# Convolution, online-trained residual MLP, local attention and bidirectional scan

A Trainium2 kernel in raw Bass, and a series of changes to it. Each change is traced through the code, then its result is given.

Each engine runs its own instruction stream, and named semaphores order them. After the first convolution and normalisation, a loop of `NS` = 16 trips trains a two-layer residual MLP. The tensor engine computes the forward pass, the transposes and the gradients, the scalar engine applies table functions and copies PSUM out, and Pool multiplies weights by `keep_e` and `keep_d` into `qe` and `q10`. The momenta stay in PSUM banks 0 to 3, where `mom_scale` scales them and `gradient` accumulates onto them; `updated` and `updated_w10` add them to the kept weights. The trained weights are then applied to the queries, and local attention and a scan follow.

## The inputs

The reference program's inputs, by name, type and shape:

~~~text
x: float32 [8, 16, 16, 64]
L0_conv_weight: float32 [144, 16, 16]
L0_conv_bias: float32 [16, 16]
L0_conv_gamma: float32 [16]
L0_conv_beta: float32 [16]
L0_conv_alpha: float32 [1]
L1_conv_Wq: float32 [64, 64]
L1_conv_Wk: float32 [64, 64]
L1_conv_Wv: float32 [64, 64]
L1_conv_w_lr: float32 [64]
L1_conv_w_forget: float32 [64]
L1_conv_w_eta: float32 [64]
L1_conv_w1_0: float32 [64, 128]
L1_conv_w2_0: float32 [128, 64]
L1_conv_w1_1: float32 [64, 128]
L1_conv_w2_1: float32 [128, 64]
L2_conv_W_qkv: float32 [192, 64]
L3_conv_in_w: float32 [64, 192]
L3_conv_in_b: float32 [192]
L3_conv_out_w: float32 [64, 64]
L3_conv_out_b: float32 [64]
L3_conv_gamma: float32 [64]
L3_conv_beta: float32 [64]
~~~

## The kernel

This version passes the check below. Parts that the changes do not touch are left out, as marked.

~~~python
from contextlib import ExitStack
import numpy as np
import concourse.bass as bass
from concourse import mybir
F32 = mybir.dt.float32
BF16 = mybir.dt.bfloat16
ALU = mybir.AluOpType
ACT = mybir.ActivationFunctionType
AX_X = mybir.AxisListType.X
B, H, W, C = 8, 16, 16, 64
BH, J = 2, 4
HW = H * W
POS = J * HW
NT = 2 * POS
P = 128
E1 = 128
NS = H
TOK = B * W
NK = 9
PADW = H + 6
NHD = 8
BANK = 512
GEPS = 1e-5
GC = 0.044715
GS = float(np.sqrt(2.0 / np.pi))
EXP_PARTS = ((0, 4), (4, NK))
NORM_BANK = (7, 7, 5)
UP_BANKS = ((0, 1, 3, 7), (0, 1, 2, 3))
POOL_SET = {"zero": 1, "inv512": 2, "xpad": 3, "bd": 5, "kv": 7, "scan": 11}
MOMENTUM = ((0, BANK // 2), (0, 0), (2, BANK // 2), (2, 0))
GRAD_SCALE = 2.0 / (W * C)
MAX_LR = 0.1
CONST_COLS = {}
def _const_layout():
    at = 0
    for name, width in (("ident", P), ("pair_half", P), ("sum16", P), ("ones64", P), ("dup64", P),
                        ("center", C), ("center_t", P), ("half_sel", 2 * P), ("tok_sel", J * P), ("gate_scale", 2),
                        ("eps", 1), ("head_sum", 2 * 32)):
        CONST_COLS[name] = (at, at + width)
        at += width
    return at
NCONST = _const_layout()
PARAM_COLS = {}
# ... lines 44 to 52 left out
NPARAM = _param_layout()
def conv_attn_scan_kernel(nc, xs_d, band_d, const_d, param_d, out_d):
    ctx = ExitStack()
    with ctx:
        def sb(name, shape):
            return ctx.enter_context(nc.sbuf_tensor(name, shape, F32))
        sems = {}
        def sem(name):
            if name not in sems:
                sems[name] = ctx.enter_context(nc.semaphore(name))
            return sems[name]
        ps = ctx.enter_context(nc.psum_tensor("ps", [P, 8, BANK], F32))
        psf = ps[:, :, :].rearrange("p b n -> p (b n)")
        const = sb("const_sb", [P, NCONST])
        param = sb("param_sb", [P, NPARAM])
        def cst(name, rows=P):
            a, b = CONST_COLS[name]
            return const[0:rows, a:b]
        def par(name):
            a, b = PARAM_COLS[name]
            return param[:, a:b]
# ... lines 74 to 170 left out
        def momentum(m, pairs=slice(0, 2)):
            bank, col = MOMENTUM[m]
            return ps[:, bank + pairs.start:bank + pairs.stop, col:col + BANK // 2]
        def two_banks(buf):
            return buf.rearrange("p (b n) -> p b n", b=2)
        th1 = ps[:, 4, P:2 * P]
        def acc_half(i):
            return slice(i * POS // 2, (i + 1) * POS // 2)
        ROW = W * (H + 1)
# ... lines 180 to 201 left out
        NWC = 4
        def seq_w(buf, lo, hi):
            return buf[:, :].rearrange("p (b w s) -> p b s w", w=W, s=H + 1)[:, lo:hi, 1:H + 1, :]
        def seq_b(buf, n):
            return buf[:, :].rearrange("p (w h s) -> p s h w", w=W, h=H)[:, 1 + 2 * n:3 + 2 * n]
        def seqs_b(buf, wc):
            n = W // NWC * H * (B + 1)
            return buf[:, wc * n:(wc + 1) * n]
        def bhw(ap, n=B):
            return ap.rearrange("p (b h w) -> p b h w", b=n, h=H)
        def shifted(buf, n):
            dy, dx = 3 * (n // 3), 3 * (n % 3)
            return buf[:, :, dy:dy + H, dx:dx + W]
        block = ctx.enter_context(nc.Block())
        @block.sync
        def _(sp):
            sp.dma_start(xs[:, :, :], xs_d).then_inc(sem("x_in"), 16)
            sp.dma_start(const[:, :], const_d).then_inc(sem("const_in"), 16)
            sp.dma_start(band[:, :], band_d).then_inc(sem("band_in"), 16)
            sp.dma_start(param[:, :], param_d).then_inc(sem("param_in"), 16)
# ... lines 222 to 226 left out
        def _(pool):
            pool.memset(zero[:, :], 0.0).then_inc(sem("pool_set"), 1)
            pool.memset(inv512[:, :], 1.0 / 512.0).then_inc(sem("pool_set"), 1)
            pool.memset(xpad[:, :, :, :], 0.0).then_inc(sem("pool_set"), 1)
            pool.memset(k_all[:, :], 0.0).then_inc(sem("pool_set"), 1)
            pool.memset(v_neg[:, :], 0.0).then_inc(sem("pool_set"), 1)
            pool.memset(kpad[:, :, :, :], 0.0).then_inc(sem("pool_set"), 1)
            pool.memset(vpad[:, :, :, :], 0.0).then_inc(sem("pool_set"), 1)
            pool.wait_ge(sem("coef_ready"), 1)
            pool.sem_inc(sem("pool_past"), 1)
            with pool.Fori(0, NS) as t:
                def kept_part(m, new):
                    pool.wait_ge(sem(new), t + 1)
                    pool.sem_inc(sem("pool_past"), 1)
                    pool.tensor_tensor(qe[:, m, :].rearrange("p (b d) -> p b d", b=8),
                                       we[:, m, :].rearrange("p (b d) -> p b d", b=8),
                                       keep_e[:, bass.ts(t, 8)].unsqueeze(2).broadcast_to([P, 8, C]),
                                       ALU.mult).then_inc(sem("kept_" + new), 1)
                def slope_factor(i, squared, ready, done):
                    pool.wait_ge(sem(squared), t + 1)
                    pool.sem_inc(sem("pool_past"), 1)
                    pool.tensor_scalar(z_e[:, i, :], z_sq[:, i, :], 6.0 * GC * GS, 2.0 * GS, ALU.mult, ALU.add).then_inc(sem("pool_link"), 1)
                    pool.wait_ge(sem(ready), t + 1)
                    pool.wait_ge(sem("pool_link"), 5 * t + 3 * i + 1)
                    pool.tensor_tensor(z_f[:, i, :], z_e[:, i, :], act_u[:, i, :], ALU.mult).then_inc(sem("pool_link"), 1)
                    pool.wait_ge(sem("pool_link"), 5 * t + 3 * i + 2)
                    pool.sem_inc(sem("pool_past"), 1)
                    pool.tensor_scalar(z_g[:, i, :], z_f[:, i, :], -1.0, None, ALU.add).then_inc(sem(done), 1)
                kept_part(1, "w11_new")
                pool.wait_ge(sem("w10_new"), 2 * t + 2)
                pool.sem_inc(sem("pool_past"), 1)
                pool.tensor_tensor(q10[:, :].rearrange("p (j e) -> p j e", j=J), w10[:, :].rearrange("p (j e) -> p j e", j=J),
                                   keep_d[:, bass.ts(t, J)].unsqueeze(2).broadcast_to([P, J, E1]),
                                   ALU.mult).then_inc(sem("kept_w10_new"), 1)
                slope_factor(0, "z0_sq", "u0_ready", "factor0")
                pool.wait_ge(sem("tanh0"), t + 1)
# ... lines 263 to 271 left out
            def separators(buf, length):
                pool.memset(buf[:, :].rearrange("p (n s) -> p n s", s=length + 1)[:, :, 0], 0.0).then_inc(sem("pool_set"), 1)
# ... lines 274 to 286 left out
            def scan_input(n):
                pool.wait_ge(sem("silu"), n + 1)
                pool.wait_ge(sem("lam_ready"), 2 * n + 2)
                pool.tensor_tensor(seq_w(inp, 2 * n, 2 * n + 2), bhw(rest)[:, 2 * n:2 * n + 2], bhw(silu)[:, 2 * n:2 * n + 2],
                                   ALU.mult).then_inc(sem("inp_ready"), 1)
            def both_along_h(n):
                cols = slice(2 * n * ROW, 2 * (n + 1) * ROW)
                pool.wait_ge(sem("scan_w"), n + 1)
                pool.tensor_tensor(sw[:, cols], sw[:, cols], rw[:, cols], ALU.add).then_inc(sem("pool_sum"), 1)
# ... lines 296 to 307 left out
        def _(act):
            act.preload_act_table_set("sqrt_and_others")
            act.wait_ge(sem("x_in"), 16)
            act.activation(sq[:, :, :], xs[:, :, :], ACT.Square).then_inc(sem("sq0"), 1)
            act.wait_ge(sem("const_in"), 16)
            act.wait_ge(sem("gvar0"), 1)
            act.activation(gst[:, 3, :], gst[:, 2, :], ACT.Sqrt, bias=cst("eps")).then_inc(sem("gstd0"), 1)
# ... lines 315 to 332 left out
            act.wait_ge(sem("kq_done"), 1)
            act.activation(sq[:, :, :], ps[:, 2:4, :], ACT.Square).then_inc(sem("kq_sq"), 1)
            act.preload_act_table_set("sqrt_and_others")
            act.activation(kraw[:, :], psf[:, 2 * BANK:4 * BANK], ACT.Copy).then_inc(sem("kraw"), 1)
            act.wait_ge(sem("kq_sum"), 1)
            act.activation(k_inv[:, :], ps[:, 0, 0:2 * J * BH], ACT.Sqrt).then_inc(sem("kq_norm"), 1)
            act.wait_ge(sem("kq_done"), 2)
            act.activation(sq[:, :, :], ps[:, 4:6, :], ACT.Square).then_inc(sem("kq_sq"), 1)
            act.wait_ge(sem("pool_set"), POOL_SET["bd"])
            act.wait_ge(sem("v_done"), 1)
            for b2 in range(BH):
                act.activation(v_neg[:, :].rearrange("p (t j g w) -> p g t j w", t=NS, j=J, g=BH)[64 * b2:64 * b2 + 64, b2],
                               psf[64 * b2:64 * b2 + 64, 6 * BANK:8 * BANK].rearrange("p (j t w) -> p t j w", j=J, t=NS),
                               ACT.Copy, scale=-1.0).then_inc(sem("v_ready"), 1)
            act.activation(qraw[:, :], psf[:, 4 * BANK:6 * BANK], ACT.Copy).then_inc(sem("qraw"), 1)
            act.wait_ge(sem("kq_sum"), 2)
            act.activation(q_inv[:, :], ps[:, 0, 2 * J * BH:4 * J * BH], ACT.Sqrt).then_inc(sem("kq_norm"), 1)
            act.preload_act_table_set("gelu_apprx_tanh_and_others")
            act.wait_ge(sem("kbd_ready"), 1)
            act.activation(k_now[:, :], k_all[:, 0:P], ACT.Copy).then_inc(sem("k_now"), 1)
            with act.Fori(0, NS) as t:
                def hidden(i, done, ready, squared):
                    act.wait_ge(sem(done), t + 1)
                    act.activation(act_u[:, i, :], ps[:, 4, P * i:P * i + P], ACT.Gelu_apprx_tanh).then_inc(sem(ready), 1)
                    act.activation(z_sq[:, i, :], ps[:, 4, P * i:P * i + P], ACT.Square).then_inc(sem(squared), 1)
                def tanh(i, out, y, th):
                    act.wait_ge(sem(y), t + 1)
                    act.activation(out, z_y[:, i, :], ACT.Tanh, scale=GS * GC).then_inc(sem(th), 1)
                def turned(m, tp, cp, scale=1.0):
                    act.wait_ge(sem(tp), t + 1)
                    act.activation(wd[:, m, :], ps[:, 6, :], ACT.Copy, scale=scale).then_inc(sem(cp), 1)
                def evicted(out, bank, col, done, ready):
                    act.wait_ge(sem(done), t + 1)
                    act.activation(out, ps[:, bank, col:col + P], ACT.Copy).then_inc(sem(ready), 1)
                hidden(0, "z0_done", "u0_ready", "z0_sq")
                turned(1, "w11_tp", "w11_d")
# ... lines 369 to 384 left out
            act.wait_ge(sem("wm_tp"), 1)
            act.activation(w10m[:, :], ps[:, 6, 0:E1], ACT.Copy, scale=1.0 / B).then_inc(sem("wm_ready"), 1)
            for i in range(2):
                for n in range(4):
                    act.wait_ge(sem("zf_done"), 4 * i + n + 1)
                    act.activation(uf[:, n * BANK:(n + 1) * BANK], ps[:, UP_BANKS[i][n], :], ACT.Gelu_apprx_tanh).then_inc(sem("uf_ready"), 1)
                if i == 0:
                    act.wait_ge(sem("wm_tp"), 2)
                    act.activation(w11m[:, :], ps[:, 6, 0:E1], ACT.Copy).then_inc(sem("wm_ready"), 1)
            act.wait_ge(sem("nvar"), 2)
            act.activation(nsm[:, 2, :], nsm[:, 1, :], ACT.Sqrt, bias=cst("eps")).then_inc(sem("nstd"), 1)
# ... lines 396 to 403 left out
            def spread_heads(n, slot):
                if n >= 2:
                    act.wait_ge(sem("att_tp"), n - 1)
                act.activation(attx[n % 2][:, :].rearrange("p (h d) -> p h d", d=C // NHD),
                               psf[:, 6 * BANK + slot * P:6 * BANK + (slot + 1) * P].unsqueeze(2).broadcast_to([P, P, C // NHD]),
                               ACT.Copy).then_inc(sem("attx_ready"), 1)
# ... lines 410 to 438 left out
            def root(q):
                act.wait_ge(sem("yvar"), 2 * q + 2)
                act.activation(yv[:, q * B:(q + 1) * B], yv[:, q * B:(q + 1) * B], ACT.Sqrt, scale=1.0 / C, bias=cst("eps"))\
                   .then_inc(sem("ystd"), 1)
# ... lines 443 to 450 left out
        def _(dve):
            linked = [0]
            def link(ins):
                linked[0] += 1
                ins.then_inc(sem("dve_link"), 1)
                dve.wait_ge(sem("dve_link"), linked[0])
# ... lines 457 to 461 left out
            def group_cols(row):
                return gst[:, row, :].rearrange("p (b g) -> p b g", b=B).unsqueeze(3).broadcast_to([P, B, C // 2, 2])
            def inner(q):
                return xpad[:, q, :, 1:C + 1].rearrange("p b (g k) -> p b g k", k=2)
            dve.wait_ge(sem("pool_set"), POOL_SET["xpad"])
            def less_mean(q):
                return dve.tensor_tensor(inner(q), xs[:, q, :].rearrange("p (b g k) -> p b g k", b=B, k=2), group_cols(0), ALU.subtract)
# ... lines 469 to 502 left out
            def group_norm(n):
                for j in (2, 3, 0, 1) if n == 2 else range(J):
                    if n == 2 and j == 0:
                        dve.wait_ge(sem("x3_ready"), 1)
                    src = xc
                    if n == 0:
                        if j == 0:
                            dve.wait_ge(sem("x1_tp"), 1)
                        if j == 2:
                            dve.wait_ge(sem("x1_ready"), 1)
                        src = psf[:, 2 * BANK:4 * BANK]
                    dve.bn_stats(nst[:, j, :], src[:, j * HW:(j + 1) * HW]).then_inc(sem("bn_part"), 1)
                if n == 0:
                    dve.wait_ge(sem("x1_ready"), 2)
                dve.wait_ge(sem("bn_part"), J * (n + 1))
                for j in range(J):
                    last = dve.bn_aggr(nmv[:, j, :], nst[:, j, :])
                link(last)
                link(dve.tensor_tensor(nsm[:, 4, :], nmv[:, :, 0], nmv[:, :, 0], ALU.mult))
                dve.tensor_copy(nsm[:, 6, :], nmv[:, :, 0])
                dve.tensor_tensor(nsm[:, 7, :], nsm[:, 4, :], nmv[:, :, 1], ALU.add).then_inc(sem("npart"), 1)
                dve.wait_ge(sem("ngroup"), n + 1)
                link(dve.tensor_copy(nsm[:, 0:2, :], ps[:, NORM_BANK[n], 0:2 * J].rearrange("p (s j) -> p s j", s=2)))
                link(dve.tensor_tensor(nsm[:, 3, :], nsm[:, 0, :], nsm[:, 0, :], ALU.mult))
                dve.tensor_tensor(nsm[:, 1, :], nsm[:, 1, :], nsm[:, 3, :], ALU.subtract).then_inc(sem("nvar"), 1)
                dve.wait_ge(sem("nstd"), n + 1)
                link(dve.reciprocal(nsm[:, 5, :], nsm[:, 2, :]))
                for j in range(J):
                    dve.tensor_scalar(xn[:, j * HW:(j + 1) * HW], xc[:, j * HW:(j + 1) * HW], nsm[:, 0, j:j + 1],
                                      nsm[:, 5, j:j + 1], ALU.subtract, ALU.mult).then_inc(sem("xn_ready"), 1)
            group_norm(0)
            for m, new in ((1, "w11_new"), (0, "w20_new"), (2, "w21_new")):
                w_or_kept = qe if m == 2 else we
                dve.tensor_copy(w_or_kept[:, m, :].rearrange("p (b d) -> p b d", b=8),
                                par("mats_e")[:, m * C:(m + 1) * C].unsqueeze(1).broadcast_to([P, 8, C]))\
                   .then_inc(sem("kept_" + new if m == 2 else new), 1)
            dve.tensor_copy(w10[:, :].rearrange("p (j e) -> p j e", j=J), par("w1_0").unsqueeze(1).broadcast_to([P, J, E1]))\
               .then_inc(sem("w10_new"), 2)
            dve.wait_ge(sem("gate_sig"), 1)
            link(dve.tensor_reduce(gsum[:, :], gates[:, :].rearrange("p (n w) -> p n w", w=W), AX_X, ALU.add))
            dve.tensor_scalar(vals[:, :], gsum[:, :], cst("gate_scale", 6)[:, 0:1], cst("gate_scale", 6)[:, 1:2], ALU.mult, ALU.add)\
               .then_inc(sem("vals"), 1)
            dve.wait_ge(sem("kq_norm"), 1)
            link(dve.tensor_scalar(k_inv[:, :], k_inv[:, :], 1e-12, None, ALU.max))
            link(dve.reciprocal(k_inv[:, :], k_inv[:, :]))
            dve.tensor_copy(nrm[:, :].rearrange("p (n c) -> p n c", c=C),
                            k_inv[:, :].unsqueeze(2).broadcast_to([P, 2 * J * BH, C])).then_inc(sem("k_spread"), 1)
            dve.wait_ge(sem("pool_set"), POOL_SET["bd"])
            dve.wait_ge(sem("kraw"), 1)
            dve.wait_ge(sem("inv_tp"), 1)
            for b2 in range(BH):
                s = slice(64 * b2, 64 * b2 + 64)
                last = dve.tensor_tensor(kbd[:, :].rearrange("p (t j g w) -> p g t j w", t=NS, j=J, g=BH)[s, b2],
                                         kraw[s, :].rearrange("p (j t w) -> p t j w", j=J, t=NS),
                                         psf[s, 2 * BANK:4 * BANK].rearrange("p (j t w) -> p t j w", j=J, t=NS), ALU.mult)
            last.then_inc(sem("kbd_ready"), 1)
            dve.wait_ge(sem("coef_ps"), 1)
            for i, buf in ((0, eta_e), (1, keep_e)):
                dve.tensor_copy(buf[:, :].rearrange("p (t j g) -> p g j t", t=NS, j=J),
                                ps[:, 1, 128 * i:128 * i + 128].rearrange("p (g j t) -> p g j t", g=BH, j=J))
            for i, buf in ((0, eta_d), (1, keep_d)):
                dve.tensor_copy(buf[:, :].rearrange("p (t j) -> p j t", t=NS),
                                ps[:, 1, 256 + 64 * i:320 + 64 * i].rearrange("p (j t) -> p j t", j=J))
            dve.tensor_copy(lrn[:, :], ps[:, 1, 384:384 + NS]).then_inc(sem("coef_ready"), 1)
            dve.wait_ge(sem("kq_norm"), 2)
            link(dve.tensor_scalar(q_inv[:, :], q_inv[:, :], 1e-12, None, ALU.max))
            link(dve.reciprocal(q_inv[:, :], q_inv[:, :]))
            dve.tensor_copy(hf[:, :].rearrange("p (n c) -> p n c", c=C),
                            q_inv[:, :].unsqueeze(2).broadcast_to([P, 2 * J * BH, C])).then_inc(sem("q_spread"), 1)
            dve.wait_ge(sem("coef_ready"), 1)
            for grad in ("g21", "m_zero"):
                dve.wait_ge(sem(grad), 1)
            def updated(m, new, grad, count):
                dve.wait_ge(sem(grad), count)
                dve.wait_ge(sem("kept_" + new), count)
                dve.tensor_tensor(two_banks(we[:, m, :]), momentum(m), two_banks(qe[:, m, :]), ALU.add).then_inc(sem(new), 1)
            def updated_w10(half, count):
                dve.wait_ge(sem("g10"), count)
                dve.wait_ge(sem("kept_w10_new"), count)
                cols = slice(half * BANK // 2, (half + 1) * BANK // 2)
                dve.tensor_tensor(w10[:, cols], momentum(3, slice(half, half + 1)), q10[:, cols], ALU.add).then_inc(sem("w10_new"), 1)
            with dve.Fori(0, NS) as t:
                def mom_scale(m):
                    v = momentum(m)
                    if m < 3:
                        v = v.rearrange("p b (i d) -> p b i d", d=C)
                        eta = eta_e[:, bass.ts(t, 8)].rearrange("p (b i) -> p b i", b=2).unsqueeze(3).broadcast_to([P, 2, 4, C])
                    else:
                        v = v.rearrange("p b (i e) -> p b i e", e=E1)
                        eta = eta_d[:, bass.ts(t, J)].rearrange("p (b i) -> p b i", b=2).unsqueeze(3).broadcast_to([P, 2, 2, E1])
                    dve.tensor_tensor(v, v, eta, ALU.mult).then_inc(sem("scaled"), 1)
                def arg(i, squared, y):
                    dve.wait_ge(sem(squared), t + 1)
                    dve.scalar_tensor_tensor(z_y[:, i, :], z_sq[:, i, :], 1.0 / GC, ps[:, 4, P * i:P * i + P], ALU.add, ALU.mult)\
                       .then_inc(sem(y), 1)
                arg(0, "z0_sq", "y0")
                updated(2, "w21_new", "g21", t + 1)
                mom_scale(1)
                mom_scale(2)
                arg(1, "z1_sq", "y1")
                mom_scale(3)
                dve.wait_ge(sem("factor1"), t + 1)
# ... lines 605 to 608 left out
                dve.scalar_tensor_tensor(dz1[:, :], z_p[:, 1, :], -2.0, ps[:, 5, 2 * P:3 * P], ALU.add, ALU.mult).then_inc(sem("dz1_ready"), 1)
                mom_scale(0)
                dve.wait_ge(sem("tok_raw"), t + 1)
                dve.wait_ge(sem("du0_done"), t + 1)
                dve.scalar_tensor_tensor(dz0_tok[:, :], tok_raw[:, 2, :], -2.0, ps[:, 5, 3 * P:4 * P], ALU.add, ALU.mult)\
                   .then_inc(sem("dz0_ready"), 1)
                updated_w10(0, t + 1)
                updated_w10(1, t + 1)
                updated(1, "w11_new", "g20", t + 1)
                updated(0, "w20_new", "g20", t + 1)
            updated(2, "w21_new", "g21", NS + 1)
            dve.wait_ge(sem("qraw"), 1)
            dve.wait_ge(sem("inv_tp"), 2)
            dve.tensor_tensor(qt[:, :], qraw[:, :], psf[:, 4 * BANK:6 * BANK], ALU.mult).then_inc(sem("qt_ready"), 1)
            dve.wait_ge(sem("w11_new"), NS + 1)
            dve.wait_ge(sem("w20_new"), NS + 1)
            link(dve.tensor_reduce(wms[:, 0:2, :], we[:, 0:2, :].rearrange("p m (b d) -> p m d b", b=8), AX_X, ALU.add))
            dve.tensor_scalar(w11s[:, :, :], wms[:, 1, :].unsqueeze(1).broadcast_to([P, 2, C]), 1.0 / B, None, ALU.mult)
            dve.tensor_scalar(wme[:, 0, :], wms[:, 0, :], 1.0 / B, None, ALU.mult).then_inc(sem("wm_sum"), 1)
            dve.wait_ge(sem("w21_new"), NS + 1)
# ... lines 629 to 636 left out
            group_norm(1)
            dve.tensor_scalar(wout[0:C, :], par("out_w")[0:C, 0:C], par("ln_gamma")[0:C], None, ALU.mult).then_inc(sem("wout"), 1)
            dve.wait_ge(sem("pool_set"), POOL_SET["kv"] - 1)
            dve.wait_ge(sem("aqkv_done"), 1)
# ... lines 641 to 643 left out
            def gate_chunk(wc):
                n = W // NWC
                dve.wait_ge(sem("og_ready"), 4)
                dve.wait_ge(sem("sum_done"), wc + 1)
                dve.tensor_tensor(bhw(tot)[:, :, :, wc * n:(wc + 1) * n],
                                  ps[:, 4 + wc, :].rearrange("p (b w h) -> p b h w", b=B, w=n),
                                  bhw(og[:, :])[:, :, :, wc * n:(wc + 1) * n], ALU.mult).then_inc(sem("tot_ready"), 1)
# ... lines 651 to 657 left out
            for first, end in EXP_PARTS:
                dve.tensor_tensor(att[:, first:end, :], scores[:, first:end, :],
                                  mx[:, :].unsqueeze(1).broadcast_to([P, end - first, P]), ALU.subtract).then_inc(sem("sub_ready"), 1)
            dve.wait_ge(sem("av_ready"), 1)
            def att_cols_of(n):
                return psf[:, n % 3 * 2 * BANK:(n % 3 + 1) * 2 * BANK]
# ... lines 664 to 671 left out
            def add_even(n):
                dve.wait_ge(sem("pv_ready"), n + 1)
                if n > 4:
                    dve.wait_ge(sem("even_sum"), n // 2 - 2)
                dve.tensor_tensor(acc[:, :], acc[:, :], prod[3], ALU.add).then_inc(sem("even_sum"), 1)
# ... lines 677 to 700 left out
            dve.tensor_tensor(xrow[:, :, :, :].rearrange("p q j (g c) -> p (q j g) c", c=C),
                              psf[:, 6 * BANK:8 * BANK].rearrange("p (n c) -> p n c", c=C),
                              bout[:, :].unsqueeze(1).broadcast_to([P, 16, C]), ALU.add).then_inc(sem("xrow_ready"), 1)
            def silu_chunk(n):
                cols = slice(n * BANK, (n + 1) * BANK)
                dve.wait_ge(sem("sig_ready"), n + 1)
                dve.scalar_tensor_tensor(silu[:, cols], ps[:, 4 + n, :], par("scan_b")[:, 1:2], sig_i[:, cols], ALU.add, ALU.mult)\
                   .then_inc(sem("silu"), 1)
            def scan_along_h(n):
                rows = slice(2 * n * ROW, 2 * (n + 1) * ROW)
                dve.wait_ge(sem("lam_ready"), 2 * n + 1)
                dve.wait_ge(sem("inp_ready"), n + 1)
                dve.tensor_tensor_scan(sw[:, rows], lam[:, rows], inp[:, rows], 0.0, ALU.mult, ALU.add)
                dve.tensor_tensor_scan(rw[:, rows][:, ::-1], lam[:, rows][:, ::-1], inp[:, rows][:, ::-1], 0.0, ALU.mult, ALU.add)\
                   .then_inc(sem("scan_w"), 1)
# ... lines 716 to 731 left out
            for q in range(2):
# ... lines 733 to 739 left out
                pr = psf[:, 2 * q * BANK:(2 * q + 2) * BANK].rearrange("p (g j s c) -> p s g j c", g=BH, j=J, s=2)[:, 1]
                rstd = yv[:, q * B:(q + 1) * B].rearrange("p (g j) -> p g j", g=BH).unsqueeze(3).broadcast_to([P, BH, J, C])
                dve.tensor_tensor(o, pr, rstd, ALU.mult).then_inc(sem("scaled_out"), 1)
            dve.wait_ge(sem("scaled_out"), 2)
            dve.tensor_tensor(xo[:, 1], xo[:, 1], xrow[:, 1], ALU.add).then_inc(sem("xo_last"), 1)
        @block.tensor
        def _(pe):
            def keep_warm(bank, n):
                for _ in range(n):
                    pe.matmul(ps[:, bank, :], zero_bf[:, 0:P], zero_bf[:, :], start=True, stop=True)
            def fill(bank, col, n, times=1):
                for _ in range(times):
                    pe.matmul(ps[:, bank, col:col + n], zero_bf[:, 0:P], zero_bf[:, 0:n], start=True, stop=True, skip_group_check=True)
            pe.wait_ge(sem("pool_set"), POOL_SET["zero"])
            keep_warm(0, 7)
            pe.wait_ge(sem("pool_set"), POOL_SET["inv512"])
            pe.wait_ge(sem("x_in"), 16)
            for q in range(2):
                pe.matmul(ps[:, 0, :], inv512[:, :], xs[:, q, :], start=(q == 0), stop=(q == 1))
# ... lines 759 to 763 left out
            pe.wait_ge(sem("band_in"), 16)
            pe.wait_ge(sem("const_in"), 16)
            for m in range(2):
                for q in range(2):
# ... lines 768 to 785 left out
            def norm_group(n):
                pe.wait_ge(sem("npart"), n + 1)
                pe.matmul(ps[:, NORM_BANK[n], 0:2 * J], cst("pair_half"), nsm[:, 6:8, :].rearrange("p s j -> p (s j)"), start=True, stop=True)\
                  .then_inc(sem("ngroup"), 1)
# ... lines 790 to 792 left out
            def normalised(n, half):
                pe.wait_ge(sem("xn_ready"), n * J + (half + 1) * J // 2)
            def project(bank, w, src, norm=None):
                for n in range(2):
                    if norm is not None:
                        normalised(norm, n)
                    mm = pe.matmul(ps[:, bank + n, :], w, src[:, n * BANK:(n + 1) * BANK], start=True, stop=True)
                return mm
            for n in range(2):
                normalised(0, n)
                mm = pe.matmul(ps[0:6, n, :], par("gates"), xn[:, n * BANK:(n + 1) * BANK], start=True, stop=True)
            mm.then_inc(sem("gate_done"), 1)
            project(2, par("wk"), xn).then_inc(sem("kq_done"), 1)
            project(4, par("wq"), xn).then_inc(sem("kq_done"), 1)
            pe.wait_ge(sem("gate_sig"), 1)
            def square_sums(col, rows=range(2 * J)):
                for i in rows:
                    mm = pe.matmul(ps[:, 0, col + BH * i:col + BH * i + BH], sq[:, i // J, (i % J) * P:(i % J + 1) * P],
                                   cst("ones64")[:, 0:P:64], start=True, stop=True)
                return mm
            def turn_all(at, src):
                for i in range(2 * J):
                    mm = pe.transpose(psf[:, at * BANK + i * P:at * BANK + (i + 1) * P], src[:, i * P:(i + 1) * P], ident)
                return mm
            pe.wait_ge(sem("kq_sq"), 1)
            square_sums(0).then_inc(sem("kq_sum"), 1)
            project(6, par("wv"), xn).then_inc(sem("v_done"), 1)
            pe.wait_ge(sem("kraw"), 1)
            pe.wait_ge(sem("k_spread"), 1)
            turn_all(2, nrm).then_inc(sem("inv_tp"), 1)
            pe.wait_ge(sem("kq_sq"), 2)
            pe.wait_ge(sem("kq_norm"), 1)
            for part in range(4):
                fill(0, 64, BANK - 64)
                mm = square_sums(2 * J * BH, range(2 * part, 2 * part + 2))
            mm.then_inc(sem("kq_sum"), 1)
            pe.wait_ge(sem("vals"), 1)
            for i, gate in ((0, 2), (1, 1)):
                for b2 in range(BH):
                    r = 3 * b2 + gate
                    pe.matmul(ps[:, 1, 128 * i + 64 * b2:128 * i + 64 * b2 + 64], const[0:6, r:r + 1].broadcast_to([6, P]),
                              vals[:, :], start=True, stop=True)
                pe.matmul(ps[:, 1, 256 + 64 * i:320 + 64 * i], cst("half_sel", 6)[:, i * P:(i + 1) * P], vals[:, :], start=True, stop=True)
            for j in range(J):
                mm = pe.matmul(ps[:, 1, 384:384 + NS], cst("tok_sel", 6)[:, j * P:(j + 1) * P], vals[:, j * NS:(j + 1) * NS],
                               start=(j == 0), stop=(j == J - 1))
            mm.then_inc(sem("coef_ps"), 1)
            pe.wait_ge(sem("v_ready"), 2)
            pe.wait_ge(sem("qraw"), 1)
            keep_warm(6, 3)
            pe.wait_ge(sem("kbd_ready"), 1)
            for bank in (2, 3):
                mm = pe.matmul(ps[:, bank, :], zero_bf[:, 0:P], zero_bf[:, :], start=True, stop=True)
            mm.then_inc(sem("g21"), 1)
            pe.wait_ge(sem("kq_norm"), 2)
            pe.wait_ge(sem("coef_ready"), 1)
            for bank in (0, 1):
                mm = pe.matmul(ps[:, bank, :], zero_bf[:, 0:P], zero_bf[:, :], start=True, stop=True)
            mm.then_inc(sem("m_zero"), 1)
            pe.wait_ge(sem("pool_set"), POOL_SET["bd"])
            with pe.Fori(0, NS) as t:
                def by_halves(bank, col, w, x, pairs=range(J)):
                    for j in pairs:
                        for h in range(2):
                            mm = pe.matmul(ps[64 * h:64 * h + 64, bank, col + 32 * j:col + 32 * j + 32],
                                           w[:, P * j + 64 * h:P * j + 64 * h + 64], x[:, 32 * j:32 * j + 32], start=True, stop=True)
                    return mm
                def by_image(bank, col, w, x):
                    for j in range(J):
                        for g in range(BH):
                            n = 32 * j + W * g
                            mm = pe.matmul(ps[64 * g:64 * g + 64, bank, col + n:col + n + W], w[:, P * j + 64 * g:P * j + 64 * g + 64],
                                           x[:, n:n + W], start=False, stop=True, skip_group_check=True)
                    return mm
                def begin(bank, col, x):
                    pe.matmul(ps[:, bank, col:col + P], ident, x, start=True, stop=False, skip_group_check=True)
                def turn(bank, col, x):
                    return pe.transpose(ps[:, bank, col:col + P], x, ident)
                def turn_weights(m):
                    for j in range(J):
                        mm = turn(6, P * j, we[:, m, P * j:P * j + P])
                    return mm
                def gradient(m, j, left, right):
                    bank, col = MOMENTUM[m]
                    col += P * (j % 2)
                    return pe.matmul(ps[:, bank + j // 2, col:col + P], left[32 * j:32 * j + 32, :], right[32 * j:32 * j + 32, :],
                                     start=False, stop=False, skip_group_check=True)
                pe.wait_ge(sem("k_now"), t + 1)
                pe.wait_ge(sem("w10_new"), 2 * t + 1)
                by_halves(4, 0, w10, k_now, (0, 1))
                pe.wait_ge(sem("w10_new"), 2 * t + 2)
                by_halves(4, 0, w10, k_now, (2, 3)).then_inc(sem("z0_done"), 1)
                pe.wait_ge(sem("w11_new"), t + 1)
                turn_weights(1).then_inc(sem("w11_tp"), 1)
                begin(5, 0, k_now[:, :])
                turn(7, 3 * P, k_now[:, :])
                pe.wait_ge(sem("w20_new"), t + 1)
                pe.wait_ge(sem("u0_ready"), t + 1)
                by_image(5, 0, we[:, 0, :], act_u[:, 0, :]).then_inc(sem("h1_ps"), 1)
                turn(7, 0, act_u[:, 0, :])
                pe.wait_ge(sem("w11_d"), t + 1)
                pe.wait_ge(sem("w21_new"), t + 1)
                turn_weights(2).then_inc(sem("w21_tp"), 1)
                pe.wait_ge(sem("y0"), t + 1)
                pe.wait_ge(sem("h1_ready"), t + 1)
                by_halves(4, P, wd[:, 1, :], h1bd).then_inc(sem("z1_done"), 1)
                turn(7, P, h1bd[:, :])
                begin(5, P, v_neg[:, bass.ts(t, P)])
                pe.matmul(ps[:, 5, P:2 * P], ident, h1bd[:, :], start=False, stop=False, skip_group_check=True)
                pe.wait_ge(sem("u1_ready"), t + 1)
                by_image(5, P, we[:, 2, :], act_u[:, 1, :]).then_inc(sem("h2_ps"), 1)
                pe.wait_ge(sem("w21_d"), t + 1)
                turn_weights(0).then_inc(sem("w20_tp"), 1)
                pe.wait_ge(sem("r_ready"), t + 1)
                by_halves(5, 2 * P, wd[:, 2, :], rbd).then_inc(sem("du1_done"), 1)
                turn(7, 2 * P, rbd[:, :]).then_inc(sem("lr_tp"), 1)
                pe.wait_ge(sem("slope1"), t + 1)
                begin(4, 3 * P, rbd[:, :])
                pe.wait_ge(sem("dz1_ready"), t + 1)
                by_image(4, 3 * P, we[:, 1, :], dz1).then_inc(sem("dh1_ps"), 1)
                pe.wait_ge(sem("tok_lr"), t + 1)
                turn(7, 0, act_u[:, 1, :])
                turn(7, P, dz1[:, :])
                pe.wait_ge(sem("slope0"), t + 1)
                turn(7, 2 * P, z_p[:, 0, :]).then_inc(sem("raw_tp"), 1)
                pe.wait_ge(sem("w20_d"), t + 1)
                pe.wait_ge(sem("dh1_ready"), t + 1)
                for j in range(J):
                    mm = pe.matmul(ps[32 * j:32 * j + 32, 5, 3 * P:4 * P], dhbd[:, 32 * j:32 * j + 32], wd[:, 0, P * j:P * j + P],
                                   start=True, stop=True)
                mm.then_inc(sem("du0_done"), 1)
                turn(6, 0, dhbd[:, :]).then_inc(sem("dh1_tp"), 1)
                u0_lr, h1_lr, r_lr, k_lr = (tok_lr[:, i, :] for i in range(4))
                u1_raw, dz1_raw = tok_raw[:, 0, :], tok_raw[:, 1, :]
                pe.wait_ge(sem("tok_raw"), t + 1)
                pe.wait_ge(sem("scaled"), 4 * t + 4)
                gradient(1, 0, dz1_raw, h1_lr)
                gradient(1, 2, dz1_raw, h1_lr)
                gradient(2, 1, u1_raw, r_lr)
                gradient(2, 3, u1_raw, r_lr).then_inc(sem("pe_round"), 1)
                pe.wait_ge(sem("pe_round"), 2 * t + 1)
                gradient(1, 1, dz1_raw, h1_lr)
                gradient(1, 3, dz1_raw, h1_lr).then_inc(sem("g11"), 1)
                gradient(2, 0, u1_raw, r_lr)
                gradient(2, 2, u1_raw, r_lr).then_inc(sem("g21"), 1)
                pe.wait_ge(sem("dz0_ready"), t + 1)
                pe.wait_ge(sem("dh_tok"), t + 1)
                gradient(3, 0, k_lr, dz0_tok)
                gradient(3, 2, k_lr, dz0_tok)
                gradient(0, 1, u0_lr, dh_tok)
                gradient(0, 3, u0_lr, dh_tok).then_inc(sem("pe_round"), 1)
                pe.wait_ge(sem("pe_round"), 2 * t + 2)
                gradient(3, 1, k_lr, dz0_tok)
                gradient(3, 3, k_lr, dz0_tok).then_inc(sem("g10"), 1)
                gradient(0, 0, u0_lr, dh_tok)
                gradient(0, 2, u0_lr, dh_tok).then_inc(sem("g20"), 1)
            pe.wait_ge(sem("w10_new"), 2 * NS + 2)
            for j in range(J):
                mm = pe.matmul(ps[:, 6, 0:E1], cst("dup64"), w10[:, j * E1:(j + 1) * E1], start=(j == 0), stop=(j == J - 1))
            mm.then_inc(sem("wm_tp"), 1)
            pe.wait_ge(sem("q_spread"), 1)
# ... lines 954 to 956 left out
            def up(w, src, i):
                for n in range(4):
                    bh, half = n // 2, n % 2
                    if i:
                        pe.wait_ge(sem("uf_ready"), 4 * i)
                    pe.matmul(ps[:, UP_BANKS[i][n], :], w[64 * bh:64 * bh + 64, :], src[64 * bh:64 * bh + 64, half * BANK:(half + 1) * BANK],
                              start=True, stop=True).then_inc(sem("zf_done"), 1)
            def down(w, bank, i):
                for n in range(4):
                    bh, half = n // 2, n % 2
                    pe.wait_ge(sem("uf_ready"), 4 * i + n + 1)
                    mm = pe.matmul(ps[64 * bh:64 * bh + 64, bank + half, :], w, uf[:, n * BANK:(n + 1) * BANK], start=True, stop=True)
                mm.then_inc(sem("hf_done"), 1)
            pe.wait_ge(sem("w11_new"), NS + 1)
            pe.wait_ge(sem("w20_new"), NS + 1)
            pe.wait_ge(sem("w21_new"), NS + 1)
            up(w10m, qt, 0)
            pe.wait_ge(sem("wm_sum"), 1)
            pe.transpose(ps[:, 6, 0:E1], w11s[:, :, :].rearrange("p g d -> p (g d)"), ident).then_inc(sem("wm_tp"), 1)
            down(wme[:, 0, :], 4, 0)
            pe.wait_ge(sem("wm_sum"), 2)
# ... lines 978 to 984 left out
            keep_warm(0, 5)
            project(2, par("attn_k"), xn, 1).then_inc(sem("aqkv_done"), 1)
            project(0, par("attn_q"), xn).then_inc(sem("aqkv_done"), 1)
            project(4, par("attn_v"), xn).then_inc(sem("aqkv_done"), 1)
            for n in range(NK):
                if n == NK - 1:
# ... lines 991 to 998 left out
            def turn_probs(slot, src):
                return pe.transpose(psf[:, 6 * BANK + slot * P:6 * BANK + (slot + 1) * P], src, ident)
# ... lines 1001 to 1029 left out
            keep_warm(0, 5)
            def feature(f, n, bank):
                bh, half = n // 2, n % 2
                pe.matmul(ps[:, bank, :], par("scan_w")[64 * bh:64 * bh + 64, f * P:(f + 1) * P],
                          xn[64 * bh:64 * bh + 64, half * BANK:(half + 1) * BANK], start=True, stop=True).then_inc(sem("feat_done"), 1)
            for n in range(4):
                if n < 2:
# ... lines 1037 to 1060 left out
            for wc in range(NWC):
# ... lines 1062 to 1065 left out
                pe.matmul(ps[:, 4 + wc, :], ident, seqs_b(fb, wc).rearrange("p (n s) -> p s n", s=B + 1)[:, 1:, :],
                          start=False, stop=True).then_inc(sem("sum_done"), 1)
            pe.wait_ge(sem("og_ready"), 4)
            pe.wait_ge(sem("tot_ready"), NWC)
# ... lines 1070 to 1077 left out
    def put(name, value):
        a, b = CONST_COLS[name]
        v = np.asarray(value, np.float32).reshape(-1, b - a)
        c[:v.shape[0], a:b] = v
# ... lines 1082 to 1108 left out
def _block_diag(m):
    out = np.zeros((2 * m.shape[0], 2 * m.shape[1]), np.float32)
    out[:m.shape[0], :m.shape[1]] = m
    out[m.shape[0]:, m.shape[1]:] = m
    return out
def kernel(x, L0_conv_weight, L0_conv_bias, L0_conv_gamma, L0_conv_beta, L0_conv_alpha, L1_conv_Wq, L1_conv_Wk, L1_conv_Wv,
# ... lines 1115 to 1126 left out
    def put(name, value):
        a, b = PARAM_COLS[name]
        blk[:, a:b] = np.asarray(value).reshape(P, b - a)
    def rows16(v):
        return np.repeat(np.asarray(v).reshape(2, 8), 16, axis=1).T
    def twice(m):
        return np.concatenate([np.asarray(m)] * 2, axis=0)
# ... lines 1134 to 1157 left out
    args = [nc.dram_tensor(n, a.shape, F32, kind="ExternalInput").ap() for n, a in arrays.items()]
    out = nc.dram_tensor("out", (P, 2, J, P), F32, kind="ExternalOutput").ap()
# ... lines 1160 to 1164 left out
~~~

## The check

Each version is built for the chip and then run in the instruction-level simulator with its race detector on. The run must end, and the outputs must be finite and agree with the reference within bounds. A version can fail by a data race (a PSUM bank conflict among them), a semaphore race, a deadlock, NaN or inf, wrong values, a read of memory that it has not written, or a refusal by the build. The simulator fills memory that was never written with NaN and refuses most reads of bytes that still belong to an earlier tile.

## Change 1, to the kernel above

~~~diff
--- before.py
+++ after.py
@@ -232,7 +232,7 @@
             pool.memset(v_neg[:, :], 0.0).then_inc(sem("pool_set"), 1)
             pool.memset(kpad[:, :, :, :], 0.0).then_inc(sem("pool_set"), 1)
             pool.memset(vpad[:, :, :, :], 0.0).then_inc(sem("pool_set"), 1)
-            pool.wait_ge(sem("coef_ready"), 1)
+            pool.wait_ge(sem("const_in"), 16)
             pool.sem_inc(sem("pool_past"), 1)
             with pool.Fori(0, NS) as t:
                 def kept_part(m, new):
@@ -532,12 +532,10 @@
                                       nsm[:, 5, j:j + 1], ALU.subtract, ALU.mult).then_inc(sem("xn_ready"), 1)
             group_norm(0)
             for m, new in ((1, "w11_new"), (0, "w20_new"), (2, "w21_new")):
-                w_or_kept = qe if m == 2 else we
-                dve.tensor_copy(w_or_kept[:, m, :].rearrange("p (b d) -> p b d", b=8),
-                                par("mats_e")[:, m * C:(m + 1) * C].unsqueeze(1).broadcast_to([P, 8, C]))\
-                   .then_inc(sem("kept_" + new if m == 2 else new), 1)
-            dve.tensor_copy(w10[:, :].rearrange("p (j e) -> p j e", j=J), par("w1_0").unsqueeze(1).broadcast_to([P, J, E1]))\
-               .then_inc(sem("w10_new"), 2)
+                dve.tensor_copy(qe[:, m, :].rearrange("p (b d) -> p b d", b=8),
+                                par("mats_e")[:, m * C:(m + 1) * C].unsqueeze(1).broadcast_to([P, 8, C])).then_inc(sem("kept_" + new), 1)
+            dve.tensor_copy(q10[:, :].rearrange("p (j e) -> p j e", j=J), par("w1_0").unsqueeze(1).broadcast_to([P, J, E1]))\
+               .then_inc(sem("kept_w10_new"), 1)
             dve.wait_ge(sem("gate_sig"), 1)
             link(dve.tensor_reduce(gsum[:, :], gates[:, :].rearrange("p (n w) -> p n w", w=W), AX_X, ALU.add))
             dve.tensor_scalar(vals[:, :], gsum[:, :], cst("gate_scale", 6)[:, 0:1], cst("gate_scale", 6)[:, 1:2], ALU.mult, ALU.add)\
@@ -570,7 +568,7 @@
             dve.tensor_copy(hf[:, :].rearrange("p (n c) -> p n c", c=C),
                             q_inv[:, :].unsqueeze(2).broadcast_to([P, 2 * J * BH, C])).then_inc(sem("q_spread"), 1)
             dve.wait_ge(sem("coef_ready"), 1)
-            for grad in ("g21", "m_zero"):
+            for grad in ("g10", "g21", "g11", "g20"):
                 dve.wait_ge(sem(grad), 1)
             def updated(m, new, grad, count):
                 dve.wait_ge(sem(grad), count)
@@ -595,6 +593,10 @@
                     dve.wait_ge(sem(squared), t + 1)
                     dve.scalar_tensor_tensor(z_y[:, i, :], z_sq[:, i, :], 1.0 / GC, ps[:, 4, P * i:P * i + P], ALU.add, ALU.mult)\
                        .then_inc(sem(y), 1)
+                updated_w10(0, t + 1)
+                updated_w10(1, t + 1)
+                updated(1, "w11_new", "g20", t + 1)
+                updated(0, "w20_new", "g20", t + 1)
                 arg(0, "z0_sq", "y0")
                 updated(2, "w21_new", "g21", t + 1)
                 mom_scale(1)
@@ -612,10 +614,10 @@
                 dve.wait_ge(sem("du0_done"), t + 1)
                 dve.scalar_tensor_tensor(dz0_tok[:, :], tok_raw[:, 2, :], -2.0, ps[:, 5, 3 * P:4 * P], ALU.add, ALU.mult)\
                    .then_inc(sem("dz0_ready"), 1)
-                updated_w10(0, t + 1)
-                updated_w10(1, t + 1)
-                updated(1, "w11_new", "g20", t + 1)
-                updated(0, "w20_new", "g20", t + 1)
+            updated_w10(0, NS + 1)
+            updated_w10(1, NS + 1)
+            updated(1, "w11_new", "g20", NS + 1)
+            updated(0, "w20_new", "g20", NS + 1)
             updated(2, "w21_new", "g21", NS + 1)
             dve.wait_ge(sem("qraw"), 1)
             dve.wait_ge(sem("inv_tp"), 2)
@@ -820,12 +822,7 @@
             pe.wait_ge(sem("kraw"), 1)
             pe.wait_ge(sem("k_spread"), 1)
             turn_all(2, nrm).then_inc(sem("inv_tp"), 1)
-            pe.wait_ge(sem("kq_sq"), 2)
-            pe.wait_ge(sem("kq_norm"), 1)
-            for part in range(4):
-                fill(0, 64, BANK - 64)
-                mm = square_sums(2 * J * BH, range(2 * part, 2 * part + 2))
-            mm.then_inc(sem("kq_sum"), 1)
+            keep_warm(1, 4)
             pe.wait_ge(sem("vals"), 1)
             for i, gate in ((0, 2), (1, 1)):
                 for b2 in range(BH):
@@ -837,18 +834,19 @@
                 mm = pe.matmul(ps[:, 1, 384:384 + NS], cst("tok_sel", 6)[:, j * P:(j + 1) * P], vals[:, j * NS:(j + 1) * NS],
                                start=(j == 0), stop=(j == J - 1))
             mm.then_inc(sem("coef_ps"), 1)
+            pe.wait_ge(sem("kq_sq"), 2)
+            pe.wait_ge(sem("kq_norm"), 1)
+            square_sums(2 * J * BH).then_inc(sem("kq_sum"), 1)
+            pe.wait_ge(sem("v_ready"), 2)
+            keep_warm(6, 2)
+            pe.wait_ge(sem("kbd_ready"), 1)
+            for bank, grad in ((2, "g10"), (3, "g21"), (0, "g11"), (1, "g20")):
+                if bank == 0:
+                    pe.wait_ge(sem("kq_norm"), 2)
+                    pe.wait_ge(sem("coef_ready"), 1)
+                pe.matmul(ps[:, bank, :], zero_bf[:, 0:P], zero_bf[:, :], start=True, stop=True).then_inc(sem(grad), 1)
             pe.wait_ge(sem("v_ready"), 2)
             pe.wait_ge(sem("qraw"), 1)
-            keep_warm(6, 3)
-            pe.wait_ge(sem("kbd_ready"), 1)
-            for bank in (2, 3):
-                mm = pe.matmul(ps[:, bank, :], zero_bf[:, 0:P], zero_bf[:, :], start=True, stop=True)
-            mm.then_inc(sem("g21"), 1)
-            pe.wait_ge(sem("kq_norm"), 2)
-            pe.wait_ge(sem("coef_ready"), 1)
-            for bank in (0, 1):
-                mm = pe.matmul(ps[:, bank, :], zero_bf[:, 0:P], zero_bf[:, :], start=True, stop=True)
-            mm.then_inc(sem("m_zero"), 1)
             pe.wait_ge(sem("pool_set"), POOL_SET["bd"])
             with pe.Fori(0, NS) as t:
                 def by_halves(bank, col, w, x, pairs=range(J)):
~~~

The change loads the initial weights into `qe` and `q10`, moves four updates to the loop top with a copy after the loop, reorders and splits the PSUM zeroing signals, and makes Pool wait on `const_in`. Two things are to be checked: whether Pool's first reads of `keep_e` and `keep_d` follow their writes, and whether each `updated` and `updated_w10` count admits only finished momentum banks.

Pool's loop opens with `kept_part(1, "w11_new")`, which waits for `w11_new` at 1 before it reads `keep_e`; the `q10` product waits for `w10_new` at 2 before it reads `keep_d`. The initial copies now raise only `kept_` semaphores, so both counts first rise at the top of the vector engine's loop. That loop stands behind `dve.wait_ge(sem("coef_ready"), 1)`, and `coef_ready` sits on the `lrn` copy, issued after the `keep_e` and `keep_d` copies on a strict FIFO queue. Pool's reads follow the writes.

The zeroing matmuls raise `g10`, `g21`, `g11` and `g20` to 1, and the vector engine waits for all four, so trip 0 adds zeros to the initial weights. Later, `g10` at t + 1 means that t trips have finished `gradient(3, 3)`, after which the trip writes only banks 0 and 1. `updated(1, ...)` and `updated(0, ...)` wait for `g20` on `gradient(0, 2)`, the trip's last matmul. `updated(2, ...)` comes behind these waits. After 16 trips each count is 1 + 16 = `NS + 1`, so every read meets finished banks.

Verdict: it passes the check.

Result: the version passed the check.

## Change 2, on top of change 1

This one passes the check and is taken as given; some later changes start from it.

~~~diff
--- before.py
+++ after.py
@@ -244,13 +244,11 @@
                                        ALU.mult).then_inc(sem("kept_" + new), 1)
                 def slope_factor(i, squared, ready, done):
                     pool.wait_ge(sem(squared), t + 1)
-                    pool.sem_inc(sem("pool_past"), 1)
                     pool.tensor_scalar(z_e[:, i, :], z_sq[:, i, :], 6.0 * GC * GS, 2.0 * GS, ALU.mult, ALU.add).then_inc(sem("pool_link"), 1)
                     pool.wait_ge(sem(ready), t + 1)
                     pool.wait_ge(sem("pool_link"), 5 * t + 3 * i + 1)
                     pool.tensor_tensor(z_f[:, i, :], z_e[:, i, :], act_u[:, i, :], ALU.mult).then_inc(sem("pool_link"), 1)
                     pool.wait_ge(sem("pool_link"), 5 * t + 3 * i + 2)
-                    pool.sem_inc(sem("pool_past"), 1)
                     pool.tensor_scalar(z_g[:, i, :], z_f[:, i, :], -1.0, None, ALU.add).then_inc(sem(done), 1)
                 kept_part(1, "w11_new")
                 pool.wait_ge(sem("w10_new"), 2 * t + 2)
@@ -749,9 +747,6 @@
             def keep_warm(bank, n):
                 for _ in range(n):
                     pe.matmul(ps[:, bank, :], zero_bf[:, 0:P], zero_bf[:, :], start=True, stop=True)
-            def fill(bank, col, n, times=1):
-                for _ in range(times):
-                    pe.matmul(ps[:, bank, col:col + n], zero_bf[:, 0:P], zero_bf[:, 0:n], start=True, stop=True, skip_group_check=True)
             pe.wait_ge(sem("pool_set"), POOL_SET["zero"])
             keep_warm(0, 7)
             pe.wait_ge(sem("pool_set"), POOL_SET["inv512"])
@@ -807,8 +802,8 @@
             project(2, par("wk"), xn).then_inc(sem("kq_done"), 1)
             project(4, par("wq"), xn).then_inc(sem("kq_done"), 1)
             pe.wait_ge(sem("gate_sig"), 1)
-            def square_sums(col, rows=range(2 * J)):
-                for i in rows:
+            def square_sums(col):
+                for i in range(2 * J):
                     mm = pe.matmul(ps[:, 0, col + BH * i:col + BH * i + BH], sq[:, i // J, (i % J) * P:(i % J + 1) * P],
                                    cst("ones64")[:, 0:P:64], start=True, stop=True)
                 return mm
~~~

## Change 3, on top of change 1

~~~diff
--- before.py
+++ after.py
@@ -232,7 +232,7 @@
             pool.memset(v_neg[:, :], 0.0).then_inc(sem("pool_set"), 1)
             pool.memset(kpad[:, :, :, :], 0.0).then_inc(sem("pool_set"), 1)
             pool.memset(vpad[:, :, :, :], 0.0).then_inc(sem("pool_set"), 1)
-            pool.wait_ge(sem("const_in"), 16)
+            pool.wait_ge(sem("coef_ready"), 1)
             pool.sem_inc(sem("pool_past"), 1)
             with pool.Fori(0, NS) as t:
                 def kept_part(m, new):
@@ -928,6 +928,7 @@
                 gradient(1, 2, dz1_raw, h1_lr)
                 gradient(2, 1, u1_raw, r_lr)
                 gradient(2, 3, u1_raw, r_lr).then_inc(sem("pe_round"), 1)
+                fill(7, 0, 2 * P)
                 pe.wait_ge(sem("pe_round"), 2 * t + 1)
                 gradient(1, 1, dz1_raw, h1_lr)
                 gradient(1, 3, dz1_raw, h1_lr).then_inc(sem("g11"), 1)
@@ -939,6 +940,7 @@
                 gradient(3, 2, k_lr, dz0_tok)
                 gradient(0, 1, u0_lr, dh_tok)
                 gradient(0, 3, u0_lr, dh_tok).then_inc(sem("pe_round"), 1)
+                fill(7, 0, 2 * P)
                 pe.wait_ge(sem("pe_round"), 2 * t + 2)
                 gradient(3, 1, k_lr, dz0_tok)
                 gradient(3, 3, k_lr, dz0_tok).then_inc(sem("g10"), 1)
~~~

The change makes Pool wait on `coef_ready` instead of `const_in` before its loop, and adds a `fill` of bank 7 after each `pe_round` increment. Two things are to be checked: whether `coef_ready` is reached without anything Pool does after that wait, and whether all readers of columns 0 to `2 * P` of bank 7 have finished when each `fill` writes them.

Pool's seven counted memsets stand above the wait, so the first seven counts of `pool_set` do not depend on it, and the vector engine's printed waits ahead of the `coef_ready` copy ask for at most 5. The first operation in Pool's loop is `kept_part(1, "w11_new")`, which waits for `w11_new` at 1. In the version it starts from, that count first rises in `updated(1, "w11_new", "g20", t + 1)`, behind `dve.wait_ge(sem("coef_ready"), 1)`. Every product of Pool's loop therefore already came after `coef_ready`; waiting for it before the loop holds back no product that `coef_ready` could need. No circle arises.

Columns 0 to `2 * P` of bank 7 last receive `turn(7, 0, act_u[:, 1, :])` and `turn(7, P, dz1[:, :])`. With `turn(7, 2 * P, z_p[:, 0, :])` beside them, these reach SBUF as `tok_raw[:, 0, :]` to `tok_raw[:, 2, :]`, which the gradients and the `dz0_tok` operation use, and the tensor engine waits for `tok_raw` at t + 1 before the first gradient, so the reads of the neighbouring columns of the bank are over too. The earlier contents were released by `tok_lr`. Both fills are issued after these waits. The next transposes into the columns come in the next trip, on the same engine, whose matmuls complete in program order. The fills' `start=True` clears bits in bank 7 only, while the gradients accumulate in banks 0 to 3.

Verdict: it passes the check.

Result: the version passed the check.

## Change 4, to the kernel above

This one passes the check and is taken as given; a later change starts from it.

~~~diff
--- before.py
+++ after.py
@@ -877,15 +877,18 @@
                     col += P * (j % 2)
                     return pe.matmul(ps[:, bank + j // 2, col:col + P], left[32 * j:32 * j + 32, :], right[32 * j:32 * j + 32, :],
                                      start=False, stop=False, skip_group_check=True)
+                fill(7, 0, BANK, 2)
                 pe.wait_ge(sem("k_now"), t + 1)
                 pe.wait_ge(sem("w10_new"), 2 * t + 1)
                 by_halves(4, 0, w10, k_now, (0, 1))
                 pe.wait_ge(sem("w10_new"), 2 * t + 2)
                 by_halves(4, 0, w10, k_now, (2, 3)).then_inc(sem("z0_done"), 1)
+                fill(7, 0, BANK)
                 pe.wait_ge(sem("w11_new"), t + 1)
                 turn_weights(1).then_inc(sem("w11_tp"), 1)
                 begin(5, 0, k_now[:, :])
                 turn(7, 3 * P, k_now[:, :])
+                fill(7, 0, 2 * P)
                 pe.wait_ge(sem("w20_new"), t + 1)
                 pe.wait_ge(sem("u0_ready"), t + 1)
                 by_image(5, 0, we[:, 0, :], act_u[:, 0, :]).then_inc(sem("h1_ps"), 1)
@@ -899,6 +902,7 @@
                 turn(7, P, h1bd[:, :])
                 begin(5, P, v_neg[:, bass.ts(t, P)])
                 pe.matmul(ps[:, 5, P:2 * P], ident, h1bd[:, :], start=False, stop=False, skip_group_check=True)
+                fill(7, 2 * P, P, 2)
                 pe.wait_ge(sem("u1_ready"), t + 1)
                 by_image(5, P, we[:, 2, :], act_u[:, 1, :]).then_inc(sem("h2_ps"), 1)
                 pe.wait_ge(sem("w21_d"), t + 1)
@@ -908,6 +912,7 @@
                 turn(7, 2 * P, rbd[:, :]).then_inc(sem("lr_tp"), 1)
                 pe.wait_ge(sem("slope1"), t + 1)
                 begin(4, 3 * P, rbd[:, :])
+                fill(4, 2 * P, P, 3)
                 pe.wait_ge(sem("dz1_ready"), t + 1)
                 by_image(4, 3 * P, we[:, 1, :], dz1).then_inc(sem("dh1_ps"), 1)
                 pe.wait_ge(sem("tok_lr"), t + 1)
@@ -916,6 +921,7 @@
                 pe.wait_ge(sem("slope0"), t + 1)
                 turn(7, 2 * P, z_p[:, 0, :]).then_inc(sem("raw_tp"), 1)
                 pe.wait_ge(sem("w20_d"), t + 1)
+                fill(6, P, 3 * P)
                 pe.wait_ge(sem("dh1_ready"), t + 1)
                 for j in range(J):
                     mm = pe.matmul(ps[32 * j:32 * j + 32, 5, 3 * P:4 * P], dhbd[:, 32 * j:32 * j + 32], wd[:, 0, P * j:P * j + P],
@@ -930,6 +936,7 @@
                 gradient(1, 2, dz1_raw, h1_lr)
                 gradient(2, 1, u1_raw, r_lr)
                 gradient(2, 3, u1_raw, r_lr).then_inc(sem("pe_round"), 1)
+                fill(7, 0, 2 * P)
                 pe.wait_ge(sem("pe_round"), 2 * t + 1)
                 gradient(1, 1, dz1_raw, h1_lr)
                 gradient(1, 3, dz1_raw, h1_lr).then_inc(sem("g11"), 1)
@@ -941,6 +948,7 @@
                 gradient(3, 2, k_lr, dz0_tok)
                 gradient(0, 1, u0_lr, dh_tok)
                 gradient(0, 3, u0_lr, dh_tok).then_inc(sem("pe_round"), 1)
+                fill(7, 0, 2 * P)
                 pe.wait_ge(sem("pe_round"), 2 * t + 2)
                 gradient(3, 1, k_lr, dz0_tok)
                 gradient(3, 3, k_lr, dz0_tok).then_inc(sem("g10"), 1)
~~~

## Change 5, on top of change 4

~~~diff
--- before.py
+++ after.py
@@ -232,7 +232,7 @@
             pool.memset(v_neg[:, :], 0.0).then_inc(sem("pool_set"), 1)
             pool.memset(kpad[:, :, :, :], 0.0).then_inc(sem("pool_set"), 1)
             pool.memset(vpad[:, :, :, :], 0.0).then_inc(sem("pool_set"), 1)
-            pool.wait_ge(sem("coef_ready"), 1)
+            pool.wait_ge(sem("const_in"), 16)
             pool.sem_inc(sem("pool_past"), 1)
             with pool.Fori(0, NS) as t:
                 def kept_part(m, new):
~~~

The change makes Pool wait on `const_in` instead of `coef_ready` before it enters its loop. Two things are to be checked: whether Pool's first `kept_part` and `q10` product read `keep_e` and `keep_d` only after the vector engine has written them, and whether the first writes of `qe` and `q10` are ordered with the vector engine's accesses to those buffers.

The vector engine fills `keep_e` and `keep_d` by copies out of PSUM bank 1, after `dve.wait_ge(sem("coef_ps"), 1)`. Pool's new wait is on `const_in`, which the constant DMA raises to 16 without regard to those copies. In trip 0, `kept_part(1, "w11_new")` then asks for `w11_new` at 1. The initial copy into `we[:, 1, :]` supplies that 1 right after `group_norm(0)`, before the vector engine has waited for `gate_sig`, `kq_norm`, `kraw`, `inv_tp` or `coef_ps`. Nothing holds Pool back from reading columns 0 to 7 of `keep_e` while they are unwritten. The `q10` product has the same fault with `keep_d`, since the initial copy puts `w10_new` at 2, but it stands later in Pool's program.

Of `qe` and `q10`, the initial copies write only `qe[:, 2, :]`, while `kept_part(1, ...)` writes `qe[:, 1, :]`. The vector engine reads that part and `q10` after `kept_w11_new` and `kept_w10_new` reach 1, which Pool's products supply, so these buffers are ordered. The run breaks at the first product, on unwritten `keep_e`.

Verdict: it reads memory that it has not written, or goes out of bounds.

Result: the version read memory that it had not written, or went out of bounds.

~~~text
RuntimeError: Attempt to read data for sbuf tensor keep_e (id: 37) accessed memory that's uninitialized
~~~

## Change 6, on top of change 2

~~~diff
--- before.py
+++ after.py
@@ -244,11 +244,13 @@
                                        ALU.mult).then_inc(sem("kept_" + new), 1)
                 def slope_factor(i, squared, ready, done):
                     pool.wait_ge(sem(squared), t + 1)
+                    pool.sem_inc(sem("pool_past"), 1)
                     pool.tensor_scalar(z_e[:, i, :], z_sq[:, i, :], 6.0 * GC * GS, 2.0 * GS, ALU.mult, ALU.add).then_inc(sem("pool_link"), 1)
                     pool.wait_ge(sem(ready), t + 1)
                     pool.wait_ge(sem("pool_link"), 5 * t + 3 * i + 1)
                     pool.tensor_tensor(z_f[:, i, :], z_e[:, i, :], act_u[:, i, :], ALU.mult).then_inc(sem("pool_link"), 1)
                     pool.wait_ge(sem("pool_link"), 5 * t + 3 * i + 2)
+                    pool.sem_inc(sem("pool_past"), 1)
                     pool.tensor_scalar(z_g[:, i, :], z_f[:, i, :], -1.0, None, ALU.add).then_inc(sem(done), 1)
                 kept_part(1, "w11_new")
                 pool.wait_ge(sem("w10_new"), 2 * t + 2)
@@ -870,6 +872,8 @@
                     col += P * (j % 2)
                     return pe.matmul(ps[:, bank + j // 2, col:col + P], left[32 * j:32 * j + 32, :], right[32 * j:32 * j + 32, :],
                                      start=False, stop=False, skip_group_check=True)
+                def whole_array(bank):
+                    pe.matmul(ps[:, bank, 0:16], zero_bf[:, 0:P], zero_bf[:, 0:16], start=False, stop=False, skip_group_check=True)
                 pe.wait_ge(sem("k_now"), t + 1)
                 pe.wait_ge(sem("w10_new"), 2 * t + 1)
                 by_halves(4, 0, w10, k_now, (0, 1))
@@ -918,7 +922,7 @@
                 u0_lr, h1_lr, r_lr, k_lr = (tok_lr[:, i, :] for i in range(4))
                 u1_raw, dz1_raw = tok_raw[:, 0, :], tok_raw[:, 1, :]
                 pe.wait_ge(sem("tok_raw"), t + 1)
-                pe.wait_ge(sem("scaled"), 4 * t + 4)
+                pe.wait_ge(sem("scaled"), 4 * t + 2)
                 gradient(1, 0, dz1_raw, h1_lr)
                 gradient(1, 2, dz1_raw, h1_lr)
                 gradient(2, 1, u1_raw, r_lr)
~~~

The change restores two `pool_past` increments, defines `whole_array`, and lowers the wait on `scaled` before the gradients from `4 * t + 4` to `4 * t + 2`. Two things are to be checked: whether the first gradient matmuls stay clear of `mom_scale(3)` and `mom_scale(0)` in the PSUM banks they share, and whether `gradient(3, ...)` and `gradient(0, ...)` still follow those two scalings.

Each trip raises `scaled` four times, in the order `mom_scale(1)`, `mom_scale(2)`, `mom_scale(3)`, `mom_scale(0)`. A wait for `4 * t + 2` covers the first two. `mom_scale(3)` is still ordered: it precedes the `dz1` operation on the vector engine's FIFO queue, and the tensor engine has waited for `dz1_ready`. `mom_scale(0)` is issued after `dz1`. The vector engine's next signal after it is `dz0_ready`, which the tensor engine awaits only after the first eight gradients.

`mom_scale(0)` reads and writes columns 256 to 511 of banks 0 and 1. `gradient(1, 0, dz1_raw, h1_lr)` writes columns 0 to 127 of bank 0 on all 128 partitions. The Trainium skill's PSUM page forbids two engines in one bank and quadrant at once, whatever the columns. Nothing orders this pair.

`gradient(3, ...)` and `gradient(0, ...)` stand behind `pe.wait_ge(sem("dz0_ready"), t + 1)`, and the `dz0_tok` operation follows both scalings in the queue, so they stay ordered. The race is in bank 0, between `mom_scale(0)` and the first gradient.

Verdict: it fails with a data race.

Result: the version failed with a data race.

~~~text
PsumBankConflict: PSUM bank conflict (core 0): PE WRITE(ps) and the earlier DVE WRITE(ps) both use PSUM bank 0, partitions 0-31, and nothing orders them: the earlier instruction is DVE instruction #81 and engine PE is only synchronized with DVE instructions through #80. Two engines may not access one 2048-byte PSUM bank within the same 32-partition quadrant at the same time, reads included and whether or not their bytes overlap (here partitions 0-127 on DVE and 0-127 on PE): the bank is one single-ported RAM per partition and the hardware does not arbitrate. On trn2 the NEFF runs to completion and NRT reports TRAINIUM_NC_ERROR_TYPE_PSUM_COLLISION (NRT_EXEC_COMPLETED_WITH_ERR, code 1004), a colliding read can return corrupted data and a colliding Activation or DVE write is mostly dropped; measured for every pairing of a PE write, an Activation read or write and a DVE read or write in one block, clean across quadrants and across banks. Order the two with a semaphore wait, or put them on different banks. (neuron-cc's scheduler fences such pairs, in a pass concourse does not run; Tile serializes the accesses to each PSUM bank.)
[cut]
~~~

## Change 7, on top of change 2

~~~diff
--- before.py
+++ after.py
@@ -244,11 +244,13 @@
                                        ALU.mult).then_inc(sem("kept_" + new), 1)
                 def slope_factor(i, squared, ready, done):
                     pool.wait_ge(sem(squared), t + 1)
+                    pool.sem_inc(sem("pool_past"), 1)
                     pool.tensor_scalar(z_e[:, i, :], z_sq[:, i, :], 6.0 * GC * GS, 2.0 * GS, ALU.mult, ALU.add).then_inc(sem("pool_link"), 1)
                     pool.wait_ge(sem(ready), t + 1)
                     pool.wait_ge(sem("pool_link"), 5 * t + 3 * i + 1)
                     pool.tensor_tensor(z_f[:, i, :], z_e[:, i, :], act_u[:, i, :], ALU.mult).then_inc(sem("pool_link"), 1)
                     pool.wait_ge(sem("pool_link"), 5 * t + 3 * i + 2)
+                    pool.sem_inc(sem("pool_past"), 1)
                     pool.tensor_scalar(z_g[:, i, :], z_f[:, i, :], -1.0, None, ALU.add).then_inc(sem(done), 1)
                 kept_part(1, "w11_new")
                 pool.wait_ge(sem("w10_new"), 2 * t + 2)
@@ -612,9 +614,9 @@
                 dve.wait_ge(sem("du0_done"), t + 1)
                 dve.scalar_tensor_tensor(dz0_tok[:, :], tok_raw[:, 2, :], -2.0, ps[:, 5, 3 * P:4 * P], ALU.add, ALU.mult)\
                    .then_inc(sem("dz0_ready"), 1)
+            updated(1, "w11_new", "g11", NS + 1)
             updated_w10(0, NS + 1)
             updated_w10(1, NS + 1)
-            updated(1, "w11_new", "g20", NS + 1)
             updated(0, "w20_new", "g20", NS + 1)
             updated(2, "w21_new", "g21", NS + 1)
             dve.wait_ge(sem("qraw"), 1)
~~~

The change restores two `pool_past` increments and, after the loop, moves the last `w11_new` update ahead of the `w10` updates, waiting on `g11` instead of `g20`. Two things are to be checked: whether `g11` at `NS + 1` covers all four `gradient(1, ...)` matmuls, and whether the read of `momentum(1)` stays clear of `gradient(0, ...)` writes in banks 0 and 1.

`g11` gets 1 from the zeroing of bank 0 and 1 per trip from `gradient(1, 3, dz1_raw, h1_lr)`, so it reaches `NS + 1` = 17 in the last trip. The other three `gradient(1, ...)` matmuls are issued earlier, and the Trainium skill's TensorE page has matmuls complete in program order. The values of `momentum(1)` are final at that count.

`momentum(1)` is columns 0 to 255 of banks 0 and 1. After `g11`, the last trip still writes these banks: `gradient(0, 1, ...)` fills columns 384 to 511 of bank 0, and (0, 3), (0, 0) and (0, 2) follow. They await `dz0_ready`, which the vector engine raises in its last loop operation before it turns to `updated(1, ...)`. Its other wait, `kept_w11_new` at 17, is met by the initial copy and Pool's 16 products, the last of which waits for `w11_new` at 16. Neither wait covers `gradient(0, 1, ...)`; `g20` comes after it, but is awaited only later. The read and that matmul can meet in bank 0 on the same partitions, where disjoint columns give no protection: a bank conflict.

Verdict: it fails with a data race.

Result: the version failed with a data race.

~~~text
PsumBankConflict: PSUM bank conflict (core 0): DVE READ(ps) and the earlier PE WRITE(ps) both use PSUM bank 0, partitions 0-31, and nothing orders them: the earlier instruction is PE instruction #1607 and engine DVE is only synchronized with PE instructions through #1602. Two engines may not access one 2048-byte PSUM bank within the same 32-partition quadrant at the same time, reads included and whether or not their bytes overlap (here partitions 0-127 on PE and 0-127 on DVE): the bank is one single-ported RAM per partition and the hardware does not arbitrate. On trn2 the NEFF runs to completion and NRT reports TRAINIUM_NC_ERROR_TYPE_PSUM_COLLISION (NRT_EXEC_COMPLETED_WITH_ERR, code 1004), a colliding read can return corrupted data and a colliding Activation or DVE write is mostly dropped; measured for every pairing of a PE write, an Activation read or write and a DVE read or write in one block, clean across quadrants and across banks. Order the two with a semaphore wait, or put them on different banks. (neuron-cc's scheduler fences such pairs, in a pass concourse does not run; Tile serializes the accesses to each PSUM bank.)
[cut]
~~~
